# A change to a kernel

A Trainium2 kernel in raw Bass. Each change is traced through the code before it is run; then its result is given, and at the end why.

## The inputs

From the reference program:

~~~python
kernel_name = 'mk_macaron_d2_jaxref_r8_ed6a13'
~~~

The reference program's inputs, by name, type and shape:

~~~text
L0_attn_x: float32 [4, 256, 256]
L0_attn_Wq: float32 [2048, 256]
L0_attn_Wk: float32 [512, 256]
L0_attn_Wv: float32 [512, 256]
L0_attn_Wo: float32 [256, 2048]
L0_ffn_w_gate_up: float32 [2048, 256]
L0_ffn_w_down: float32 [256, 1024]
L1_attn_W_qkv: float32 [768, 256]
L1_attn_W_o: float32 [256, 256]
L1_ffn_gate_w: float32 [8, 256]
L1_ffn_w_gate: float32 [8, 256, 176]
L1_ffn_w_up: float32 [8, 256, 176]
L1_ffn_w_down: float32 [8, 176, 256]
L1_ffn_sw_gate: float32 [256, 704]
L1_ffn_sw_up: float32 [256, 704]
L1_ffn_sw_down: float32 [704, 256]
L1_ffn_shared_gate_w: float32 [256, 1]
~~~

## The kernel

This version passes the check below. Parts that the changes do not touch are left out, as marked.

~~~python
import math
from contextlib import ExitStack
import concourse.bass as bass
from concourse import mybir
P = 128
D = 256
KD = D // P
NB = 4
S = 256
TOK = NB * S
TT = TOK // P
HALF = TOK // 2
TPH = HALF // P
UPH = 2
INTER = 1024
JF = INTER // P
E, I_EXP, I_SH = 8, 176, 704
JM = -(-(E * I_EXP + I_SH) // P)
GATES = E + 1
GLU = 3 * D
H0, KV0 = 16, 4
GRP = H0 // KV0
SC0 = P ** -0.5
NS0 = 2 * H0
RU = KV0 + H0
# ... lines 26 to 30 left out
EPS = 1e-5
SX = 2.0 ** 6
SW = 2.0 ** 10
SH = 2.0 ** 5
SQ = 2.0 ** 4
SP = 2.0 ** 10
SR = 2.0 ** 8
A_N, B_N, C_N, D_N = GLU + D, 4 * D, GLU, D
F32, F16, BF16 = mybir.dt.float32, mybir.dt.float16, mybir.dt.bfloat16
ALU = mybir.AluOpType
ACT = mybir.ActivationFunctionType
AX = mybir.AxisListType
PASSES = ((0, 0), (0, 1), (1, 0))
def macaron(nc, x_in, wa_in, wb_in, wc_in, wd_in, wg_in, rope0_in, rope1_in, mask_in, idf_in,
# ... lines 45 to 47 left out
    with ctx:
        def sb(name, shape, dt):
            return ctx.enter_context(nc.sbuf_tensor(name, shape, dt))
        def sem(name):
            return ctx.enter_context(nc.semaphore(name))
        WA = sb("WA", [P, A_N * (JF + 1)], F32)
        WB = sb("WB", [P, B_N * (JF + 1)], F32)
        WC = sb("WC", [P, C_N * (JM + 1)], F32)
        WD = WB[:, 0:D_N * 9]
        WA16 = WA[:, 0:A_N * JF].bitcast(F16).rearrange("p (c s n) -> p c s n", c=JF, s=2)
# ... lines 58 to 60 left out
        WGR = sb("WGR", [P, KD, 16], F32)
        WGS = sb("WGS", [P, 2, KD, 16], F16)
        X = sb("X", [P, TT, D], F32)
        XT = sb("XT", [P, 2, KD, TOK], F16)
        XN = sb("XN", [P, 2, 2, D], F32)
        BST = sb("BST", [P, NB, 2, 6], F32)
        MV = sb("MV", [P, NB, 2, 2], F32)
        RSTD = sb("RSTD", [P, NB, 2, 2], F32)
        NHALF = sb("NHALF", [P, 2], F32)
# ... lines 70 to 73 left out
        KVR = sb("KVR", [P, NK0 + 2 * TT * KV0 * P], F16)
        KT0 = KVR[:, 0:NK0].rearrange("p (s g t) -> p s g t", s=2, g=KV0)
        V0 = KVR[:, NK0:].rearrange("p (s t n) -> p s t n", s=2, t=TT)
        KZ1 = KVR[:, 0:H1 * HALF].rearrange("p (h t) -> p h t", h=H1)
        QT1 = KVR[:, H1 * HALF:].rearrange("p (h t) -> p h t", t=HALF)
        ARENA = sb("ARENA", [P, 3584], F32)
# ... lines 80 to 83 left out
        HH = ARENA[:, 0:1024].bitcast(F16).rearrange("p (a s n) -> p a s n", a=2, s=2)
# ... lines 85 to 87 left out
        RC = ARENA[:, 2048:2560].rearrange("p (a t e f) -> p a t e f", a=2, t=TPH, e=E)
        RL = ARENA[:, 2560:2624].rearrange("p (t n) -> p t n", t=TPH)
        RE = ARENA[:, 2624:3136].rearrange("p (a t n) -> p a t n", a=8, t=TPH)
        CMB = sb("CMB", [P, TPH, P], F16)
        CBT = sb("CBT", [P, 2, HALF], F16)
        ST = sb("ST", [P, 2, 4, 2], F32)
# ... lines 94 to 99 left out
        MASK = sb("MASK", [P, P], BF16)
        IDH = sb("IDH", [P, P], F16)
        IDB = sb("IDB", [P, P], BF16)
        IDF = sb("IDF", [P, P], F32)
        ZERO = sb("ZERO", [P, P], F16)
        SWT = sb("SWT", [P, 1], F32)
        LNSP = sb("LNSP", [P, 1], F32)
        TRI = sb("TRI", [P, E, E], F32)
        SEL = sb("SEL", [P, JM * P], F16)
        PS = ctx.enter_context(nc.psum_tensor("PS", [P, 8, 512], F32))
        GATE, UP, COMB = (4, 7), 5, 6
        QB, OB = 4, 7
# ... lines 112 to 131 left out
        v_in, v_hi, v_lo = sem("v_in"), sem("v_hi"), sem("v_lo")
# ... lines 133 to 144 left out
        def after(eng, semaphore, count):
            if not isinstance(count, int) or count > 0:
                eng.wait_ge(semaphore, count)
        TILES = [JF, JF, JM, JM]
        STEPS = [0, 2 * JF, 4 * JF, 4 * JF + 2 * JM, 4 * JF + 4 * JM]
        GLU_TURN, GLU_OF = [0, 2, 3, 6], [0, 2, 3, 5]
        Y_SCALE = [0.5 / (SH * SW), 1.0 / (SQ * SW), 0.5 / (SH * SW), 0.5 / (SH * SW), 1.0 / (SQ * SW),
                   0.5 / (SH * SW)]
        TURNS = [(n, h) for n in range(5) for h in range(2)] + [(5, 0), (6, 0), (5, 1), (6, 1)]
        NORMS = [t for t in TURNS if t[0] != 5]
        ROUTED = [(3, 0), (3, 1), (6, 0), (6, 1)]
        def turn_count(n, u):
            return UPH * TURNS.index((n, u // UPH)) + u % UPH
        def norm_count(n, u):
            return UPH * NORMS.index((n, u // UPH)) + u % UPH
        def steps_before(f, hf):
            return STEPS[f] + hf * TILES[f]
        def y_ready(eng, phase, u):
            hf = u // UPH
            if phase in GLU_OF:
                f = GLU_OF.index(phase)
                eng.wait_ge(down_done, steps_before(f, hf) + TILES[f])
            elif phase == 1:
                eng.wait_ge(proj_done, NS0 * hf + NS0 - 1 + u % UPH)
            else:
                eng.wait_ge(proj1_done, u + 1)
        def weights(f):
            return WA16 if f < 2 else WC16
        def y_tiles(u):
            return PS[:, u, :].rearrange("p (t n) -> p t n", t=2)
        def split_a(j):
            return j, WA[:, ds((j + 1) * A_N, A_N)], WA16[:, j, 0, :], WA16[:, j, 1, :], 1
        def split_b(j):
            raw = WB[:, ds((j + 1) * B_N, B_N)].rearrange("p (h n) -> p h n", h=2)
            return JF + j, raw, WB16[:, ds(2 * j, 2), 0, :], WB16[:, ds(2 * j, 2), 1, :], 1
        def split_c(number, c):
            return number, WC[:, ds((c + 1) * C_N, C_N)], WC16[:, c, 0, :], WC16[:, c, 1, :], 1
        def split_d(j):
            return 3 * JF + 2 * j + 1, WD[:, ds((j + 1) * D_N, D_N)], WD16[:, j, 0, :], WD16[:, j, 1, :], 2
        W_ALL = 5 * JF + 1
        def share(x, i):
            if len(x.shape) == 3:
                return x[:, i, :]
            n = x.shape[1] // 2
            return x[:, i * n:(i + 1) * n]
        def wait_split(eng, count):
            eng.wait_ge(w_lo, count)
            eng.wait_ge(w_lo_pool, count)
        def splits(f, hf, j):
            if (f, hf) == (0, 0):
                return [] if isinstance(j, int) and j >= JF - 2 else [split_a(j + 2)]
            if (f, hf) == (0, 1):
                return [split_b(j)]
            if (f, hf) == (1, 0):
                return [split_c(2 * JF + j, j)]
            if (f, hf) == (1, 1):
                return [split_c(3 * JF + 2 * j, JF + j), split_d(j)]
            if (f, hf) == (2, 0) and isinstance(j, int) and j == 0:
                return [split_c(W_ALL - 1, JM - 1)]
            return []
        HOSTED = {(0, 0): (0, 1), (0, 1): (1, 0), (1, 0): (2, 1), (1, 1): (3, 0), (2, 0): (3, 1),
                  (2, 1): (4, 0), (3, 0): (6, 1), (3, 1): None}
        def run_glu(eng, f, hf, step, side):
            first = 5 if HOSTED[f, hf] in ROUTED else 3
            for j in range(first):
                step(f, hf, j, j % 2)
                side(f, hf, j)
            pairs = (TILES[f] - 1) // 2 - ((f, hf) == (0, 0))
            with eng.Fori((first - 1) // 2, pairs) as pair:
                for e in range(2):
                    step(f, hf, 2 * pair + 1 + e, 1 - e)
            for j in range(2 * pairs + 1, TILES[f]):
                step(f, hf, j, j % 2)
        def lagged(i, x, k, n):
            if isinstance(i, int) and not 0 <= 4 * i + x - k < 4 * n:
                return None
            return (i - 1 if x < k else i), (x - k) % 4
        P0, P1 = H0 // 2, H1 // 4
        N_CONST = 3
        ROUTE_STEPS = 14
        def half_of(q, hf):
            return slice(hf * HALF, (hf + 1) * HALF)
        def odd_bank(hf):
            return 2 * (1 - hf)
        @block.sync
        def _(sp):
            x3 = x_in.rearrange("b (t p) d -> p (b t) d", p=P)
            o3 = out.rearrange("b (t p) d -> p (b t) d", p=P)
            sp.dma_start(X[:, 0:TPH, :], x3[:, 0:TPH, :]).then_inc(dma_x[0], 16)
            sp.dma_start(WA[:, A_N:2 * A_N], wa_in[:, 0:A_N]).then_inc(dma_a[0], 16)
            sp.dma_start(WA[:, 2 * A_N:3 * A_N], wa_in[:, A_N:2 * A_N]).then_inc(dma_a[1], 16)
            sp.dma_start(X[:, TPH:, :], x3[:, TPH:, :]).then_inc(dma_x[1], 16)
            sp.dma_start(WA[:, 3 * A_N:4 * A_N], wa_in[:, 2 * A_N:3 * A_N]).then_inc(dma_a[2], 16)
            sp.dma_start(WA[:, 4 * A_N:5 * A_N], wa_in[:, 3 * A_N:4 * A_N]).then_inc(dma_a[3], 16)
            sp.dma_start(WA[:, 5 * A_N:], wa_in[:, 4 * A_N:]).then_inc(dma_a[4], 16)
            sp.dma_start(WB[:, B_N:], wb_in).then_inc(dma_b[0], 16)
            sp.dma_start(WC[:, C_N:9 * C_N], wc_in[:, 0:8 * C_N]).then_inc(dma_c[0], 16)
            sp.dma_start(WC[:, 9 * C_N:], wc_in[:, 8 * C_N:]).then_inc(dma_c[1], 16)
            sp.wait_ge(proj_done, 2 * NS0)
            sp.dma_start(WD[:, D_N:], wd_in).then_inc(dma_d, 16)
            for u in range(NB):
                sp.wait_ge(x_sum, 5 * NB + u + 1)
                sp.dma_start(o3[:, 2 * u:2 * u + 2, :], X[:, 2 * u:2 * u + 2, :]).then_inc(dma_out, 16)
            sp.wait_ge(dma_out, 16 * NB)
        @block.gpsimd
        def _(pool):
# ... lines 251 to 255 left out
            pl.memset(CMB[:, :, :], 0.0).then_inc(zeroed, 1)
            pl.memset(SWT[:, :], SW).then_inc(zeroed, 1)
            pool.wait_ge(zeroed, 6)
            pl.dma_start(SEL[0:32, :], sel_in).then_inc(dma_sel, 16)
            def turn(n, hf):
                for u in range(UPH * hf, UPH * hf + UPH):
                    c = norm_count(n, u)
                    pool.wait_ge(bn_done, 2 * c + 2)
                    pl.tensor_scalar(RSTD[:, u, 0, :], MV[:, u, :, 1], SX ** -2, EPS * SX ** -2,
                                     ALU.mult, ALU.add).then_inc(var_scaled, 1)
                    pool.wait_ge(var_scaled, c + 1)
                    pl.tensor_tensor(RSTD[:, u, 1, :], RSTD[:, u, 0, :], NHALF[:, :],
                                     ALU.pow).then_inc(rstd_done, 1)
            def split(c, raw, hi, lo, back):
                r = share(raw, 1)
                pool.wait_ge(w_hi, c + 1)
                pl.tensor_tensor(r, r, SWT[:, :].broadcast_to(list(r.shape)), ALU.mult).then_inc(w_scaled, 1)
                pool.wait_ge(w_scaled, c + 1)
                pl.tensor_tensor(share(lo, 1), r, share(hi, 1), ALU.subtract).then_inc(w_lo_pool, 1)
            def glu_step(f, hf, j, a):
                for x in splits(f, hf, j):
                    split(*x)
            def glu_side(f, hf, j):
                if j == 0:
                    turn(*HOSTED[f, hf])
            def rope_sine(r, a):
                pool.wait_ge(rope_swap, 2 * r + 2)
                t2 = T2[:, a, :].rearrange("p (b t) -> p b t", b=2)
                pl.tensor_tensor(t2, t2, ROPE0[:, 1:2, :].broadcast_to([P, 2, S]), ALU.mult).then_inc(rope_sin, 1)
            def rope_add(r, a):
                pool.wait_ge(rope_cos, r + 1)
                pool.wait_ge(rope_sin, r + 1)
                after(pool, rope_lo, r)
                pl.tensor_tensor(T3[:, :], T1[:, a, :], T2[:, a, :], ALU.add).then_inc(rope_sum, 1)
            def step0(hf, p, x):
                st, r = NS0 * hf + 4 * p + x, RU * hf + KV0 + 2 * p
                more, before = not (isinstance(p, int) and p == P0 - 1), not (isinstance(p, int) and p == 0)
                if x == 0 and before:
                    rope_add(r + 1, 1)
                if x == 2 and more:
                    rope_add(r + 2, 0)
                pool.wait_ge(recip_done, st + 1)
                pr = PR0[:, x % 2, :].rearrange("p (q k) -> p q k", q=2)
                rs = ST[:, x % 2, 3, :].rearrange("p (q k) -> p q k", k=1)
                pl.tensor_tensor(pr, pr, rs.broadcast_to([P, 2, S]), ALU.mult).then_inc(norm_done, 1)
                if x % 2 and more:
                    rope_sine(r + 2 + x // 2, x // 2)
            def attention0(hf, n, th):
                for i in range(KV0):
                    rope_sine(RU * hf + i, i % 2)
                    rope_add(RU * hf + i, i % 2)
                turn(n, th)
                for i in range(2):
                    rope_sine(RU * hf + KV0 + i, i % 2)
                    rope_add(RU * hf + KV0 + i, i % 2)
                for x in range(4):
                    step0(hf, 0, x)
                with pool.Fori(1, P0 - 1) as p:
                    for x in range(4):
                        step0(hf, p, x)
                for x in range(4):
                    step0(hf, P0 - 1, x)
            def attention1(hf, n, th):
                for i in range(TPH):
# ... lines 320 to 325 left out
                    pool.wait_ge(qk1_hi, 2 * t + 2)
                    q4 = QK1[:, a, 0:H1, :].rearrange("p h (c s n) -> p h c s n", c=2, s=2)
                    k4 = QK1[:, a, H1:, :].rearrange("p h (s c n) -> p h s c n", c=2, s=2)
                    pl.tensor_tensor(q4[:, :, :, 1, :], t4[:, 0:H1].broadcast_to([P, H1, 2, DH1]),
                                     q4[:, :, :, 0, :], ALU.subtract).then_inc(qk1_lo, 1)
                    pl.tensor_tensor(k4[:, :, 1, :, :], t4[:, H1:].broadcast_to([P, H1, 2, DH1]),
                                     k4[:, :, 0, :, :], ALU.subtract).then_inc(qk1_lo, 1)
                    if i == 1:
                        turn(n, th)
            split(*split_a(0))
            turn(0, 0)
            split(*split_a(1))
            run_glu(pool, 0, 0, glu_step, glu_side)
            run_glu(pool, 0, 1, glu_step, glu_side)
            pool.wait_ge(dma_const, 16 * N_CONST)
            attention0(0, 1, 1)
            attention0(1, 2, 0)
            run_glu(pool, 1, 0, glu_step, glu_side)
            run_glu(pool, 1, 1, glu_step, glu_side)
            run_glu(pool, 2, 0, glu_step, lambda f, hf, j: None)
# ... lines 346 to 363 left out
        def _(act):
# ... lines 365 to 370 left out
            def split(c, raw, hi, lo, back):
                after(act, w_lo, c - back + 1)
                after(act, w_lo_pool, c - back + 1)
                sc.activation(hi, raw, ACT.Copy, scale=SW).then_inc(w_hi, 1)
            def turn_high(n, hf):
                for u in range(UPH * hf, UPH * hf + UPH):
                    act.wait_ge(turned, turn_count(n, u) + 1)
                    sc.activation(XT[:, 0, :, u * S:(u + 1) * S],
                                  PS[:, u, :].rearrange("p (k t) -> p k t", k=KD), ACT.Copy).then_inc(turned_hi, 1)
            def routing(n, hf):
                m = ROUTED.index((n, hf))
                act.wait_ge(route, ROUTE_STEPS * m + 2)
                sc.activation(RE[:, 1, :, 0:E], RE[:, 0, :, 0:E], ACT.Exp).then_inc(route_act, 1)
                sc.activation(RE[:, 1, :, E:GATES], RL[:, :, E:GATES], ACT.Tanh, scale=0.5).then_inc(route_act, 1)
            def glu_step(f, hf, j, a):
                st = steps_before(f, hf) + j
# ... lines 387 to 389 left out
                after(act, gated, st)
                sc.activation(T1[:, 0, :], PS[:, GATE[a], :], ACT.Tanh, scale=0.5 / (SX * SW)).then_inc(tanh_done, 1)
                for x in splits(f, hf, j):
                    split(*x)
# ... lines 394 to 397 left out
                after(act, down_done, st if isinstance(j, int) and j == 0 else st - 1)
                sc.activation(HH[:, a, 0, :], T3[:, :], ACT.Copy).then_inc(hid_hi, 1)
            def glu_side(f, hf, j):
                t = HOSTED[f, hf]
                if t and j == 2:
                    turn_high(*t)
                if t in ROUTED and j == 3:
                    routing(*t)
            def rope_swapped(r, bank, a):
                act.wait_ge(rope_in, r + 1)
                after(act, rope_sum, r - 1)
                lo, hi = slice(0, P // 2), slice(P // 2, P)
                sc.activation(T2[lo, a, :], PS[hi, bank, :], ACT.Copy).then_inc(rope_swap, 1)
                sc.activation(T2[hi, a, :], PS[lo, bank, :], ACT.Copy).then_inc(rope_swap, 1)
            def rope_high(r, hi):
                act.wait_ge(rope_sum, r + 1)
                sc.activation(hi, T3[:, :], ACT.Copy).then_inc(rope_hi, 1)
            def step0(hf, p, x):
                st, r = NS0 * hf + 4 * p + x, RU * hf + KV0 + 2 * p
                more, before = not (isinstance(p, int) and p >= P0 - 1), not (isinstance(p, int) and p in (0, P0))
                if lagged(p, x, 2, P0):
                    act.wait_ge(pt_done, st - 1)
                    after(act, pv_done, st - 3)
                    bank = odd_bank(hf) + 1 if x % 2 else 6
                    sc.activation(PT0[:, x % 2, 0, :], PS[:, bank, :], ACT.Copy, scale=SP).then_inc(pt_hi, 1)
                if lagged(p, x, 0, P0):
                    act.wait_ge(shift_done, st + 1)
                    bank = odd_bank(hf) if x % 2 else 5
                    for qt in range(2):
                        sc.activation(PR0[:, x % 2, qt * S:(qt + 1) * S], PS[:, bank, qt * S:(qt + 1) * S],
                                      ACT.Exp, bias=ST[:, x % 2, 1, qt:qt + 1], scale=SC0 / SQ ** 2,
                                      accum_out=ST[:, x % 2, 2, qt:qt + 1]).then_inc(exp_done, 1)
                if lagged(p, x, 3, P0):
                    act.wait_ge(pv_done, st - 2)
                    sc.activation(OT0[:, 1 - x % 2, 0, :], PS[:, OB, 0:S], ACT.Copy, scale=1 / SP).then_inc(ot_hi, 1)
                if x % 2 and more:
                    rope_swapped(r + 2 + x // 2, QB, x // 2)
                if x == 0 and before:
                    act.wait_ge(scores, st)
                    rope_high(r + 1, QT0[:, 1, 0, :])
                if x == 2 and more:
                    act.wait_ge(scores, st)
                    rope_high(r + 2, QT0[:, 0, 0, :])
            def attention0(hf, n, th):
                r = RU * hf
                for i in range(KV0):
                    rope_swapped(r + i, QB + i % 2, i % 2)
                    if i:
                        rope_high(r + i - 1, KT0[:, 0, i - 1, :])
                    if hf:
                        step0(0, P0, i) if i < 3 else None
                rope_high(r + KV0 - 1, KT0[:, 0, KV0 - 1, :])
                for i in range(TPH):
                    t = TPH * hf + i
                    act.wait_ge(v_in, t + 1)
                    sc.activation(V0[:, 0, t, :], PS[:, 6 + i % 2, :], ACT.Copy, scale=SQ / (SX * SW)).then_inc(v_hi, 1)
                turn_high(n, th)
                for i in range(2):
                    rope_swapped(r + KV0 + i, QB + i, i)
                for i in range(2):
                    rope_high(r + KV0 + i, QT0[:, i, 0, :])
                for x in range(4):
                    step0(hf, 0, x)
                with act.Fori(1, P0 - 1) as p:
                    for x in range(4):
                        step0(hf, p, x)
                for x in range(4):
                    step0(hf, P0 - 1, x)
            def copies1(hf, i):
                t = TPH * hf + i
                act.wait_ge(qk1_turned, t + 1)
                q = PS[:, 6, :].bitcast(F16).rearrange("p (h t) -> p h t", t=P)
                k = PS[P // 2:, 7, :].bitcast(F16).rearrange("p (h t) -> p h t", t=P)
                after(act, pv1_done, NG1 * hf)
                sc.activation(QT1[:, :, i * P:(i + 1) * P], q, ACT.Copy).then_inc(q1_copied, 1)
                act.wait_ge(kz_zero, 2)
                act.wait_ge(k1_copied, t + 1)
                sc.activation(KZ1.rearrange("p (h e) t -> p h e t", e=2)[P // 2:, :, 1, i * P:(i + 1) * P], k,
                              ACT.Copy).then_inc(q1_copied, 1)
            def step1(hf, p, q):
                g = NG1 * hf + 4 * p + q
                if lagged(p, q, 2, P1):
                    act.wait_ge(pt1_done, g - 1)
                    after(act, pv1_done, g - 3)
                    sc.activation(PT1[:, q % 2, 0, :], PS[:, 6:8, :].rearrange("p a n -> p (a n)")[:, 0:768],
                                  ACT.Copy).then_inc(pt1_hi, 1)
                if lagged(p, q, 0, P1):
                    act.wait_ge(shifted1, g + 1)
                    bank = 4 if q % 2 else 2 * hf
                    sc.activation(PR1[:, q % 2, :].rearrange("p (b n) -> p b n", b=2),
                                  PS[:, bank:bank + 2, 0:384], ACT.Exp, bias=LNSP[:, :],
                                  scale=SC1 / SQ ** 2).then_inc(exp1_done, 1)
            def attention1(hf, n, th):
                for i in range(TPH):
                    t, a = TPH * hf + i, i % 2
                    act.wait_ge(v1_in, t + 1)
                    sc.activation(VB1[:, 0, t, :, 0:DH1], PS[:, 4 + a, 0:D].rearrange("p (h n) -> p h n", n=DH1),
                                  ACT.Copy, scale=SQ / (SX * SW)).then_inc(v1_hi, 1)
                    act.wait_ge(rope1_sum, t + 1)
                    if i >= 2:
# ... lines 498 to 501 left out
                    sc.activation(q4[:, :, :, 0, :], t4[:, 0:H1].broadcast_to([P, H1, 2, DH1]),
                                  ACT.Copy).then_inc(qk1_hi, 1)
                    sc.activation(k4[:, :, 0, :, :], t4[:, H1:].broadcast_to([P, H1, 2, DH1]),
                                  ACT.Copy).then_inc(qk1_hi, 1)
                    if i:
                        copies1(hf, i - 1)
# ... lines 508 to 522 left out
            act.wait_ge(dma_wg, 16)
            sc.activation(WGS[:, 0, :, :], WGR[:, :, :], ACT.Copy, scale=SW).then_inc(wg_hi, 1)
            act.wait_ge(dma_a[1], 16)
            split(*split_a(1))
# ... lines 527 to 546 left out
        def _(dve):
            v = nc.vector
            def split(c, raw, hi, lo, back):
                dve.wait_ge(w_hi, c + 1)
                v.scalar_tensor_tensor(share(lo, 0), share(raw, 0), SW, share(hi, 0), ALU.mult,
                                       ALU.subtract).then_inc(w_lo, 1)
            def add_phase(phase, u):
                y_ready(dve, phase, u)
                v.scalar_tensor_tensor(X[:, 2 * u:2 * u + 2, :], y_tiles(u), Y_SCALE[phase],
                                       X[:, 2 * u:2 * u + 2, :], ALU.mult, ALU.add).then_inc(x_sum, 1)
            def turn_stats(n, hf):
                phase = n - 1 if n < 5 else 4
                for u in range(UPH * hf, UPH * hf + UPH):
                    c = norm_count(n, u)
                    if n:
                        add_phase(phase, u)
                        dve.wait_ge(x_sum, phase * NB + u + 1)
                    else:
                        dve.wait_ge(dma_x[hf], 16)
                    for t in range(2):
                        v.bn_stats(BST[:, u, t, :], X[:, 2 * u + t, :]).then_inc(bn_half, 1)
                    dve.wait_ge(bn_half, 2 * c + 2)
                    for t in range(2):
                        v.bn_aggr(MV[:, u, t, :], BST[:, u, t, :]).then_inc(bn_done, 1)
            def turn_norm(n, hf):
                for u in range(UPH * hf, UPH * hf + UPH):
                    dve.wait_ge(rstd_done, norm_count(n, u) + 1)
                    for t in range(2):
                        v.tensor_scalar(XN[:, u % 2, t, :], X[:, 2 * u + t, :], MV[:, u, t, 0:1],
                                        RSTD[:, u, 1, t:t + 1], ALU.subtract, ALU.mult).then_inc(xn_done, 1)
            def turn_low(n, hf):
                for u in range(UPH * hf, UPH * hf + UPH):
                    dve.wait_ge(turned_hi, turn_count(n, u) + 1)
                    v.tensor_tensor(XT[:, 1, :, u * S:(u + 1) * S], PS[:, u, :].rearrange("p (k t) -> p k t", k=KD),
                                    XT[:, 0, :, u * S:(u + 1) * S], ALU.subtract).then_inc(turned_lo, 1)
            made = [0]
            def link(ins):
                made[0] += 1
                ins.then_inc(route, 1)
                dve.wait_ge(route, made[0])
            def per_expert(x):
                return x.broadcast_to([P, TPH, E])
# ... lines 589 to 618 left out
            def routing_turned(n, hf):
                dve.wait_ge(cmb_turned, ROUTED.index((n, hf)) + 1)
                v.tensor_copy(CBT[:, hf, :], PS[:, 2 * hf + 1, 0:HALF // 2].bitcast(F16)).then_inc(cbt_done, 1)
# ... lines 622 to 641 left out
            def glu_side(f, hf, j):
                t = HOSTED[f, hf]
                if t is None:
                    if j == 1:
                        add_phase(5, 0)
                        add_phase(5, 1)
                    return
                if j < 3:
                    (turn_stats, turn_norm, turn_low)[j](*t)
                if t in ROUTED and j >= 3:
                    (routing_ranks, routing_weights)[j - 3](*t)
            def glu(f, hf):
                run_glu(dve, f, hf, glu_step, glu_side)
                if HOSTED[f, hf] in ROUTED:
                    routing_turned(*HOSTED[f, hf])
            def rope_cosine(r, bank, a):
                dve.wait_ge(rope_swap, 2 * r + 2)
                after(dve, rope_sum, r - 1)
                v.tensor_tensor(T1[:, a, :].rearrange("p (b t) -> p b t", b=2),
                                PS[:, bank, :].rearrange("p (b t) -> p b t", b=2),
                                ROPE0[:, 0:1, :].broadcast_to([P, 2, S]), ALU.mult).then_inc(rope_cos, 1)
            def rope_low(r, lo, hi):
                dve.wait_ge(rope_hi, r + 1)
                v.tensor_tensor(lo, T3[:, :], hi, ALU.subtract).then_inc(rope_lo, 1)
            def step0(hf, p, x):
                st, r = NS0 * hf + 4 * p + x, RU * hf + KV0 + 2 * p
                more, before = not (isinstance(p, int) and p >= P0 - 1), not (isinstance(p, int) and p in (0, P0))
                if lagged(p, x, 0, P0):
                    dve.wait_ge(scores, st + 1)
                    bank = odd_bank(hf) if x % 2 else 5
                    v.tensor_reduce(ST[:, x % 2, 0, :], PS[:, bank, :].rearrange("p (q k) -> p q k", q=2),
                                    AX.X, ALU.max).then_inc(max_done, 1)
                    dve.wait_ge(max_done, st + 1)
                    v.tensor_scalar(ST[:, x % 2, 1, :], ST[:, x % 2, 0, :], -SC0 / SQ ** 2, None,
                                    ALU.mult).then_inc(shift_done, 1)
                if x == 0 and before:
                    rope_cosine(r + 1, QB, 1)
                if x == 2 and more:
                    rope_cosine(r + 2, QB, 0)
                if x == 1 and before:
                    rope_low(r + 1, QT0[:, 1, 1, :], QT0[:, 1, 0, :])
                if x == 3 and more:
                    rope_low(r + 2, QT0[:, 0, 1, :], QT0[:, 0, 0, :])
                if lagged(p, x, 2, P0):
                    dve.wait_ge(pt_hi, st - 1)
                    bank = odd_bank(hf) + 1 if x % 2 else 6
                    v.scalar_tensor_tensor(PT0[:, x % 2, 1, :], PS[:, bank, :], SP, PT0[:, x % 2, 0, :], ALU.mult,
                                           ALU.subtract).then_inc(pt_lo, 1)
                if lagged(p, x, 0, P0):
                    dve.wait_ge(exp_done, 2 * st + 2)
                    v.reciprocal(ST[:, x % 2, 3, :], ST[:, x % 2, 2, :]).then_inc(recip_done, 1)
                if lagged(p, x, 3, P0):
                    dve.wait_ge(ot_hi, st - 2)
                    v.scalar_tensor_tensor(OT0[:, 1 - x % 2, 1, :], PS[:, OB, 0:S], 1 / SP, OT0[:, 1 - x % 2, 0, :],
                                           ALU.mult, ALU.subtract).then_inc(ot_lo, 1)
            def attention0(hf, n, th):
                r = RU * hf
                for i in range(KV0):
                    rope_cosine(r + i, QB + i % 2, i % 2)
                    if i:
                        rope_low(r + i - 1, KT0[:, 1, i - 1, :], KT0[:, 0, i - 1, :])
                    if hf:
                        step0(0, P0, i) if i < 3 else None
                rope_low(r + KV0 - 1, KT0[:, 1, KV0 - 1, :], KT0[:, 0, KV0 - 1, :])
                for i in range(TPH):
                    t = TPH * hf + i
                    dve.wait_ge(v_hi, t + 1)
                    v.scalar_tensor_tensor(V0[:, 1, t, :], PS[:, 6 + i % 2, :], SQ / (SX * SW), V0[:, 0, t, :],
                                           ALU.mult, ALU.subtract).then_inc(v_lo, 1)
                    if i == 1:
                        turn_stats(n, th)
                turn_norm(n, th)
                turn_low(n, th)
                for i in range(2):
                    rope_cosine(r + KV0 + i, QB + i, i)
                for i in range(2):
                    rope_low(r + KV0 + i, QT0[:, i, 1, :], QT0[:, i, 0, :])
                for x in range(4):
                    step0(hf, 0, x)
                with dve.Fori(1, P0 - 1) as p:
                    for x in range(4):
                        step0(hf, p, x)
                for x in range(4):
                    step0(hf, P0 - 1, x)
            def copies1(hf, i):
                t = TPH * hf + i
                dve.wait_ge(qk1_turned, t + 1)
                dve.wait_ge(kz_zero, 2)
                after(dve, pv1_done, NG1 * hf)
                k = PS[0:P // 2, 7, :].bitcast(F16).rearrange("p (h t) -> p h t", t=P)
                v.tensor_copy(KZ1.rearrange("p (h e) t -> p h e t", e=2)[0:P // 2, :, 0, i * P:(i + 1) * P],
                              k).then_inc(k1_copied, 1)
            def step1(hf, p, q):
                g = NG1 * hf + 4 * p + q
                a = q % 2
                if lagged(p, q, 0, P1):
# ... lines 738 to 743 left out
                    v.tensor_scalar(MB1[:, a, :], ST[:, a, 0:2, :].rearrange("p q b -> p (q b)"), -1.0, None,
                                    ALU.mult).then_inc(shift1_done, 1)
                if lagged(p, q, 2, P1):
                    dve.wait_ge(pt1_hi, g - 1)
                    v.tensor_tensor(PT1[:, a, 1, :], PS[:, 6:8, :].rearrange("p a n -> p (a n)")[:, 0:768],
                                    PT1[:, a, 0, :], ALU.subtract).then_inc(pt1_lo, 1)
                if item := lagged(p, q, 3, P1):
                    a = 1 - a
# ... lines 752 to 755 left out
                    v.tensor_tensor(O1S[:, TPH * hf:TPH * hf + 4, ds((4 * item[0] + item[1]) * DH1, DH1)], o[:, :, 0:DH1],
                                    R1[:, a, :].rearrange("p (t n) -> p t n", n=1).broadcast_to([P, 4, DH1]),
                                    ALU.mult).then_inc(o1_done, 1)
            def attention1(hf, n, th):
                for i in range(TPH):
# ... lines 761 to 830 left out
        def _(pe):
            te = nc.tensor
            def product(dst, left, right, first=True, last=True):
                for n, (a, b) in enumerate(PASSES):
                    ins = te.matmul(dst, left(a), right(b), start=first and n == 0, stop=last and n == 2,
                                    skip_group_check=True)
                return ins
            def turn(n, hf):
                for u in range(UPH * hf, UPH * hf + UPH):
                    if n == 5:
                        pe.wait_ge(o1_done, NG1 * (hf + 1))
                    else:
                        pe.wait_ge(xn_done, 2 * norm_count(n, u) + 2)
                    for t in range(2):
                        for k in range(KD):
                            src = O1S[:, 2 * u + t, k * P:(k + 1) * P] if n == 5 else XN[:, u % 2, t, k * P:(k + 1) * P]
                            ins = te.transpose(PS[:, u, k * S + t * P:k * S + (t + 1) * P], src, IDF[:, :])
                    ins.then_inc(turned, 1)
            def clear(hf):
                for u in range(UPH * hf, UPH * hf + UPH):
                    te.matmul(PS[:, u, :], ZERO[:, :], SEL[:, 0:512], start=True, stop=False, skip_group_check=True)
            def route_logits(n, hf):
                pe.wait_ge(turned_lo, turn_count(n, UPH * hf + 1) + 1)
                if (n, hf) == (3, 0):
                    pe.wait_ge(wg_lo, 1)
                for t in range(TPH):
                    tok = slice((TPH * hf + t) * P, (TPH * hf + t + 1) * P)
                    for k in range(KD):
                        ins = product(PS[:, 2 * hf, t * 16:(t + 1) * 16], lambda s: XT[:, s, k, tok],
                                      lambda s: WGS[:, s, k, :], k == 0, k == KD - 1)
                ins.then_inc(logits, 1)
            def route_turn(n, hf):
                m = ROUTED.index((n, hf))
                pe.wait_ge(route, ROUTE_STEPS * (m + 1))
                for t in range(TPH):
                    ins = te.transpose(PS[:, 2 * hf + 1, :].bitcast(F16)[:, t * P:(t + 1) * P], CMB[:, t, :], IDH[:, :])
                ins.then_inc(cmb_turned, 1)
            def down(f, hf, j, a, st):
                pe.wait_ge(hid_lo, st + 1)
                w = weights(f)
                for t in range(TPH):
                    ins = product(y_tiles(UPH * hf + t // 2)[:, t % 2, :], lambda s: HH[:, a, s, t * P:(t + 1) * P],
                                  lambda s: w[:, j, s, 2 * D:3 * D], first=False, last=False)
                ins.then_inc(down_done, 1)
            def last_down(f, hf):
                j = TILES[f] - 1
                down(f, hf, j, j % 2, steps_before(f, hf) + j)
# ... lines 878 to 912 left out
                def side(f, hf, j):
                    t = HOSTED[f, hf]
                    if t and j == 2:
                        turn(*t)
                    if t in ROUTED and j == 3:
                        route_logits(*t)
# ... lines 919 to 921 left out
            def queries(hf, h, bank, r, read):
                pe.wait_ge(rope_cos, read)
                for k in range(KD):
                    ins = product(PS[:, bank, :], lambda s: WB16[:, h, s, k * P:(k + 1) * P],
                                  lambda s: XT[:, s, k, hf * HALF:(hf + 1) * HALF], k == 0, k == KD - 1)
                ins.then_inc(rope_in, 1)
            def step0(hf, p, x):
                st, r = NS0 * hf + 4 * p + x, RU * hf + KV0 + 2 * p
                a = x % 2
                if lagged(p, x, 0, P0):
                    g = p // (GRP // 2)
                    if x % 2 == 0:
                        pe.wait_ge(rope_lo, r + x // 2 + 1)
                    after(pe, exp_done, 2 * st - 2)
                    bank = odd_bank(hf) if a else 5
                    for qt in range(2):
                        q0 = a * S + qt * P
                        ins = product(PS[:, bank, qt * S:(qt + 1) * S], lambda s: QT0[:, x // 2, s, q0:q0 + P],
                                      lambda s: KT0[:, s, g, a * S:(a + 1) * S], True, qt == 1)
                        if qt == 0:
                            te.matmul(PS[:, bank, P:S], IDB[:, :], MASK[:, :], start=False, stop=True,
                                      skip_group_check=True)
                    ins.then_inc(scores, 1)
                if lagged(p, x, 2, P0):
                    pe.wait_ge(norm_done, st - 1)
                    after(pe, pt_lo, st - 3)
                    bank = odd_bank(hf) + 1 if a else 6
                    for qt in range(2):
                        for kt in range(2):
                            ins = te.transpose(PS[:, bank, kt * S + qt * P:kt * S + (qt + 1) * P],
                                               PR0[:, a, qt * S + kt * P:qt * S + (kt + 1) * P], IDF[:, :])
                    ins.then_inc(pt_done, 1)
                if item := lagged(p, x, 3, P0):
                    pp, xx = item
                    g = pp // (GRP // 2)
                    pe.wait_ge(pt_lo, st - 2)
                    after(pe, ot_lo, st - 3)
                    for kt in range(2):
                        ins = product(PS[:, OB, 0:S], lambda s: V0[:, s, TPH * hf + 2 * (xx % 2) + kt, ds(g * P, P)],
                                      lambda s: PT0[:, xx % 2, s, kt * S:(kt + 1) * S], kt == 0, kt == 1)
                    ins.then_inc(pv_done, 1)
                if item := lagged(p, x, 4, P0):
                    pp, xx = item
                    pe.wait_ge(ot_lo, st - 3)
                    for t in range(2):
                        ins = product(y_tiles(UPH * hf + xx % 2)[:, t, :], lambda s: OT0[:, xx % 2, s, t * P:(t + 1) * P],
                                      lambda s: WB16[:, 2 * pp + xx // 2, s, D:2 * D], False, False)
                    ins.then_inc(proj_done, 1)
                if x % 2 == 0 and not (isinstance(p, int) and p >= P0 - 1):
                    queries(hf, 2 * p + 2 + x // 2, QB, r + 2 + x // 2, r + 2 + x // 2)
            def attention0(hf, n, th):
                r = RU * hf
                tok = slice(hf * HALF, (hf + 1) * HALF)
                pe.wait_ge(turned_lo, turn_count(1, UPH * hf + 1) + 1)
                for i in range(KV0):
                    after(pe, rope_cos, r + i - 1)
                    for k in range(KD):
                        ins = product(PS[:, QB + i % 2, :], lambda s: WA16[:, i, s, GLU + k * P:GLU + (k + 1) * P],
                                      lambda s: XT[:, s, k, tok], k == 0, k == KD - 1)
                    ins.then_inc(rope_in, 1)
                    if hf:
                        step0(0, P0, i)
                    elif i == 0:
                        last_down(0, 1)
                for i in range(TPH):
                    t = TPH * hf + i
                    if i >= 2:
                        pe.wait_ge(v_lo, t - 1)
                    for k in range(KD):
                        ins = product(PS[:, 6 + i % 2, :].rearrange("p (c n) -> p c n", c=2),
                                      lambda s: XT[:, s, k, t * P:(t + 1) * P],
                                      lambda s: WA16[:, 4 + 2 * k:6 + 2 * k, s, GLU:], k == 0, k == KD - 1)
                    ins.then_inc(v_in, 1)
                if hf == 0:
                    wait_split(pe, 2 * JF)
                for i in range(2):
                    queries(hf, i, QB + i, r + KV0 + i, r + KV0)
                turn(n, th)
                clear(hf)
                pe.wait_ge(turned_lo, turn_count(n, UPH * th + 1) + 1)
                for x in range(4):
                    step0(hf, 0, x)
                with pe.Fori(1, P0 - 1) as p:
                    for x in range(4):
                        step0(hf, p, x)
                for x in range(4):
                    step0(hf, P0 - 1, x)
            def turn_qk(hf, i):
                t, a = TPH * hf + i, i % 2
                pe.wait_ge(qk1_lo, 2 * t + 2)
                after(pe, q1_copied, 2 * t)
                for x in range(H1):
                    src = QK1[:, a, :, :].rearrange("p h n -> p (h n)")[:, x * P:(x + 1) * P]
                    dst = PS[:, 6 if x < H1 // 2 else 7, :].bitcast(F16)
                    y = x % (H1 // 2)
                    ins = te.transpose(dst[:, y * P:(y + 1) * P], src, IDH[:, :])
                ins.then_inc(qk1_turned, 1)
# ... lines 1019 to 1108 left out
            def left_down(f, hf):
                return lambda: None, lambda: last_down(f, hf)
            def last_steps0():
                step0(1, P0, 1)
                step0(1, P0, 2)
                step0(1, P0, 3)
# ... lines 1115 to 1133 left out
    def feats(w):
        return np.stack([w[:P], w[P:]], axis=1)
    def glu(gate, up, down):
        n = -(-gate.shape[1] // P) * P
        g, u, d = np.zeros((D, n), np.float32), np.zeros((D, n), np.float32), np.zeros((n, D), np.float32)
        g[:, :gate.shape[1]], u[:, :gate.shape[1]], d[:gate.shape[1]] = gate, up, down
        return [np.concatenate([feats(g[:, c:c + P]).reshape(P, D), feats(u[:, c:c + P]).reshape(P, D),
                                d[c:c + P]], axis=1) for c in range(0, n, P)]
# ... lines 1142 to 1159 left out
    scale = f(SQ / (SX * SW))
    def angles(n, half):
        inv = f(1.0) / np.power(f(10000.0), (np.arange(0, 2 * half, 2, dtype=f) / f(2 * half)))
        return np.repeat(np.arange(n, dtype=f)[:, None] * inv[None, :], 2, axis=1)
# ... lines 1164 to 1179 left out
def kernel(**inputs):
# ... lines 1181 to 1187 left out
    for name, a in zip(names, [t["L0_attn_x"]] + _pack(np, t) + _tables(np)):
        a = np.ascontiguousarray(a)
        arrays[name + "_dram"] = a
        args.append(nc.dram_tensor(name + "_dram", a.shape, mybir.dt.from_np(a.dtype), kind="ExternalInput").ap())
    args.append(nc.dram_tensor("out_dram", (NB, S, D), F32, kind="ExternalOutput").ap())
# ... lines 1193 to 1195 left out
~~~

## The check

Each version is built for the chip and then run in the instruction-level simulator with its race detector on. The run must end, and the outputs must be finite and agree with the reference within bounds. A version can fail by a data race, a semaphore race, a deadlock, NaN or inf, wrong values, a read of memory that it has not written, or a refusal by the build. The simulator fills memory that was never written with NaN and refuses most reads of bytes that still belong to an earlier tile.

## Change 1, to the kernel above

~~~diff
--- before.py
+++ after.py
@@ -226,6 +226,8 @@
             return slice(hf * HALF, (hf + 1) * HALF)
         def odd_bank(hf):
             return 2 * (1 - hf)
+        def value_bank(hf, i):
+            return 2 * hf + i if i < 2 else 4 + i
         @block.sync
         def _(sp):
             x3 = x_in.rearrange("b (t p) d -> p (b t) d", p=P)
@@ -301,13 +303,15 @@
                 if x % 2 and more:
                     rope_sine(r + 2 + x // 2, x // 2)
             def attention0(hf, n, th):
-                for i in range(KV0):
+                for i in range(KV0 + 2):
+                    if i == KV0:
+                        rope_add(RU * hf + i - 1, 1)
                     rope_sine(RU * hf + i, i % 2)
-                    rope_add(RU * hf + i, i % 2)
-                turn(n, th)
-                for i in range(2):
-                    rope_sine(RU * hf + KV0 + i, i % 2)
-                    rope_add(RU * hf + KV0 + i, i % 2)
+                    if i not in (0, KV0):
+                        rope_add(RU * hf + i - 1, 1 - i % 2)
+                    if i == (3 if hf else 2):
+                        turn(n, th)
+                rope_add(RU * hf + KV0 + 1, 1)
                 for x in range(4):
                     step0(hf, 0, x)
                 with pool.Fori(1, P0 - 1) as p:
@@ -332,8 +336,8 @@
                                      k4[:, :, 0, :, :], ALU.subtract).then_inc(qk1_lo, 1)
                     if i == 1:
                         turn(n, th)
+            turn(0, 0)
             split(*split_a(0))
-            turn(0, 0)
             split(*split_a(1))
             run_glu(pool, 0, 0, glu_step, glu_side)
             run_glu(pool, 0, 1, glu_step, glu_side)
@@ -440,20 +444,31 @@
                     rope_high(r + 2, QT0[:, 0, 0, :])
             def attention0(hf, n, th):
                 r = RU * hf
+                def value_high(i):
+                    t = TPH * hf + i
+                    act.wait_ge(v_in, t + 1)
+                    sc.activation(V0[:, 0, t, :], PS[:, value_bank(hf, i), :], ACT.Copy,
+                                  scale=SQ / (SX * SW)).then_inc(v_hi, 1)
                 for i in range(KV0):
                     rope_swapped(r + i, QB + i % 2, i % 2)
                     if i:
                         rope_high(r + i - 1, KT0[:, 0, i - 1, :])
-                    if hf:
-                        step0(0, P0, i) if i < 3 else None
+                    if hf and i < 3:
+                        step0(0, P0, i)
+                    if not hf and i >= 2:
+                        value_high(i - 2)
+                if hf:
+                    value_high(0)
+                    value_high(1)
                 rope_high(r + KV0 - 1, KT0[:, 0, KV0 - 1, :])
-                for i in range(TPH):
-                    t = TPH * hf + i
-                    act.wait_ge(v_in, t + 1)
-                    sc.activation(V0[:, 0, t, :], PS[:, 6 + i % 2, :], ACT.Copy, scale=SQ / (SX * SW)).then_inc(v_hi, 1)
+                value_high(2)
+                rope_swapped(r + KV0, QB, 0)
+                value_high(3)
+                if hf:
+                    rope_swapped(r + KV0 + 1, QB + 1, 1)
                 turn_high(n, th)
-                for i in range(2):
-                    rope_swapped(r + KV0 + i, QB + i, i)
+                if not hf:
+                    rope_swapped(r + KV0 + 1, QB + 1, 1)
                 for i in range(2):
                     rope_high(r + KV0 + i, QT0[:, i, 0, :])
                 for x in range(4):
@@ -554,9 +569,9 @@
                 y_ready(dve, phase, u)
                 v.scalar_tensor_tensor(X[:, 2 * u:2 * u + 2, :], y_tiles(u), Y_SCALE[phase],
                                        X[:, 2 * u:2 * u + 2, :], ALU.mult, ALU.add).then_inc(x_sum, 1)
-            def turn_stats(n, hf):
+            def turn_stats(n, hf, units=range(UPH)):
                 phase = n - 1 if n < 5 else 4
-                for u in range(UPH * hf, UPH * hf + UPH):
+                for u in (UPH * hf + i for i in units):
                     c = norm_count(n, u)
                     if n:
                         add_phase(phase, u)
@@ -696,24 +711,33 @@
                                            ALU.mult, ALU.subtract).then_inc(ot_lo, 1)
             def attention0(hf, n, th):
                 r = RU * hf
+                def value_low(i):
+                    t = TPH * hf + i
+                    dve.wait_ge(v_hi, t + 1)
+                    v.scalar_tensor_tensor(V0[:, 1, t, :], PS[:, value_bank(hf, i), :], SQ / (SX * SW),
+                                           V0[:, 0, t, :], ALU.mult, ALU.subtract).then_inc(v_lo, 1)
                 for i in range(KV0):
                     rope_cosine(r + i, QB + i % 2, i % 2)
                     if i:
                         rope_low(r + i - 1, KT0[:, 1, i - 1, :], KT0[:, 0, i - 1, :])
-                    if hf:
-                        step0(0, P0, i) if i < 3 else None
+                    if hf and i < 3:
+                        step0(0, P0, i)
+                    if not hf:
+                        turn_stats(n, th, (i,)) if i < 2 else value_low(i - 2)
+                if hf:
+                    turn_stats(n, th)
+                    value_low(0)
+                    value_low(1)
+                turn_norm(n, th)
                 rope_low(r + KV0 - 1, KT0[:, 1, KV0 - 1, :], KT0[:, 0, KV0 - 1, :])
-                for i in range(TPH):
-                    t = TPH * hf + i
-                    dve.wait_ge(v_hi, t + 1)
-                    v.scalar_tensor_tensor(V0[:, 1, t, :], PS[:, 6 + i % 2, :], SQ / (SX * SW), V0[:, 0, t, :],
-                                           ALU.mult, ALU.subtract).then_inc(v_lo, 1)
-                    if i == 1:
-                        turn_stats(n, th)
-                turn_norm(n, th)
+                value_low(2)
+                rope_cosine(r + KV0, QB, 0)
+                value_low(3)
+                if hf:
+                    rope_cosine(r + KV0 + 1, QB + 1, 1)
                 turn_low(n, th)
-                for i in range(2):
-                    rope_cosine(r + KV0 + i, QB + i, i)
+                if not hf:
+                    rope_cosine(r + KV0 + 1, QB + 1, 1)
                 for i in range(2):
                     rope_low(r + KV0 + i, QT0[:, i, 1, :], QT0[:, i, 0, :])
                 for x in range(4):
@@ -972,6 +996,13 @@
             def attention0(hf, n, th):
                 r = RU * hf
                 tok = slice(hf * HALF, (hf + 1) * HALF)
+                def values(i):
+                    t = TPH * hf + i
+                    for k in range(KD):
+                        ins = product(PS[:, value_bank(hf, i), :].rearrange("p (c n) -> p c n", c=2),
+                                      lambda s: XT[:, s, k, t * P:(t + 1) * P],
+                                      lambda s: WA16[:, 4 + 2 * k:6 + 2 * k, s, GLU:], k == 0, k == KD - 1)
+                    ins.then_inc(v_in, 1)
                 pe.wait_ge(turned_lo, turn_count(1, UPH * hf + 1) + 1)
                 for i in range(KV0):
                     after(pe, rope_cos, r + i - 1)
@@ -983,20 +1014,19 @@
                         step0(0, P0, i)
                     elif i == 0:
                         last_down(0, 1)
-                for i in range(TPH):
-                    t = TPH * hf + i
-                    if i >= 2:
-                        pe.wait_ge(v_lo, t - 1)
-                    for k in range(KD):
-                        ins = product(PS[:, 6 + i % 2, :].rearrange("p (c n) -> p c n", c=2),
-                                      lambda s: XT[:, s, k, t * P:(t + 1) * P],
-                                      lambda s: WA16[:, 4 + 2 * k:6 + 2 * k, s, GLU:], k == 0, k == KD - 1)
-                    ins.then_inc(v_in, 1)
+                    else:
+                        values(i - 1)
+                for i in range(0 if hf else KV0 - 1, TPH):
+                    values(i)
                 if hf == 0:
                     wait_split(pe, 2 * JF)
-                for i in range(2):
-                    queries(hf, i, QB + i, r + KV0 + i, r + KV0)
+                queries(hf, 0, QB, r + KV0, r + KV0 - 1)
+                if hf:
+                    queries(hf, 1, QB + 1, r + KV0 + 1, r + KV0)
                 turn(n, th)
+                if not hf:
+                    queries(hf, 1, QB + 1, r + KV0 + 1, r + KV0)
+                pe.wait_ge(v_lo, TPH * (hf + 1))
                 clear(hf)
                 pe.wait_ge(turned_lo, turn_count(n, UPH * th + 1) + 1)
                 for x in range(4):
~~~

### Trace

1. The diff, hunk by hunk.
 - `value_bank(hf, i)`: new; hf 0 gives PSUM banks 0, 1, 6, 7; hf 1 gives 2, 3, 6, 7.
 - Pool `attention0`: the sine runs one item ahead of the add; `turn` moves inside the loop (T1, T2, T3, `rope_sin`, `rope_sum`).
 - Pool start: `turn(0, 0)` precedes `split(*split_a(0))`.
 - ACT `attention0`: `value_high` calls interleaved; `rope_swapped` of queries 0 and 1 moved.
 - DVE `turn_stats` gains `units`; DVE `attention0` is reordered (`v_lo`, `bn_done`, `rope_cos`).
 - PE `attention0`: `values` interleaved, the `v_lo` wait inside the loop removed, `v_lo >= TPH*(hf+1)` added before `clear`, queries split around `turn`, first `read` lowered by one.

2. Banks 0 and 1 for hf 0. Could an earlier reader still hold them? They last held the transposes of turn (1,0). PE starts with `pe.wait_ge(turned_lo, turn_count(1, UPH * hf + 1) + 1)`, and each `turned_lo` follows `turned_hi`, so both readers are done. `values(0)` comes after K1, `values(1)` after K2, `values(2)` (bank 6) after K3, then `values(3)` (bank 7). Bank 7 served the GLU; `last_down(0, 1)` waits for the last `hid_lo` before it. Four distinct banks, so the removed `v_lo` wait protected no reuse that still exists here.

3. Banks 2 and 3 for hf 1. The half-0 tail used them: scores in 2, transposes in 3. PE runs `step0(0, P0, 0..3)` before any value. At x=1 it waits `norm_done >= 32`, which follows the exp of step 31, hence bank 2's readers are finished. At x=2 it waits `pt_lo >= 32`, closing bank 3 and bank 6. At x=3 it waits `ot_lo >= 32`, closing bank 7. The projection sums for half 0 live in banks 0 and 1, untouched by these values.

4. Later overwrites of the values. `clear(0)` writes banks 0, 1 and `clear(1)` writes 2, 3. The new line waits `v_lo >= 4` or `>= 8`; DVE makes exactly four per half. The same wait covers bank 6 (first transpose at x=2) and bank 7 (`OB` at x=3). `turn` writes banks 2, 3 for hf 0 and 0, 1 for hf 1, never the value banks of that half. The matmul with `start=True` clears bits of its own bank only, and each value product spans a whole bank.

5. Query banks. Query 0 goes to bank 4 with `read = r + KV0 - 1`, so `rope_cos >= 3` for hf 0. Bank 4 last held K2, index 2, whose cosine is the third increment and itself waits for the swap. That is sufficient. Query 1 in bank 5 waits `rope_cos >= 4`, covering K3. For hf 1 the numbers are 23 and 24. Then the first scores overwrite bank 5 after `rope_lo >= 5`: is cosine 5 complete by then? DVE issues `rope_cosine(r+KV0+1)` before `rope_low(r+KV0)`; the DVE queue is strict FIFO. `rope_low` 4 also needs `rope_hi` 5, which ACT issues after swap 5. The next in-loop query waits `rope_cos >= 6`. Bank 5 is closed.

6. Pool order for hf 0: sine0; sine1, add0; sine2, add1, turn; sine3, add2; add3, sine4; sine5, add4; add5. Buffers: add index k uses a = k%2: add0 uses `1 - 1 % 2 = 0`, add1 uses 1, add3 is called with 1, add4 with `1 - 5 % 2 = 0`, add5 with 1. Six adds, no omission. T2 slot 0 is rewritten by swap 2 only after `rope_sum >= 1`; T1 has the same guard. T3 is guarded by `after(pool, rope_lo, r)`.

7. Does the hf 0 order deadlock? Sine1 needs swap1, which needs no add. Swap2 needs add0, issued before sine2. ACT `rope_high` 1 needs add1, which needs swap2 and cosine 1, `rope_lo` 1; ACT issues swap2 first. Pool `turn(1, 1)` needs `bn_done` of units 2 and 3, which DVE issues at i=0 and 1; these need `down_done >= 16`, made by `last_down(0, 1)` right after K0. DVE low2 needs high2, add2, which follows the turn whose statistics are already issued. Low3 needs add3, whose wait `rope_lo >= 3` is low2. Cosine 4 needs query 0, needing only `rope_cos >= 3`. PE `turn` needs `turn_norm`, issued before low3. ACT swap 5 comes after `turn_high`, matching PE's query 1 after `turn`, and DVE's cosine 5 after `turn_low`. No cycle.

8. The hf 1 order. DVE does its two statistics after low22. Low22 needs add22, and Pool issues add22 before the turn at i=3. Statistics need `proj_done >= 31` and 32, made by PE tail steps 2 and 3; K23 before tail 3 needs `rope_cos >= 22`, already issued. `turn_norm` needs only Pool's turn; then low23 needs add23, right after that turn. PE issues both queries before `turn`; ACT swaps 24 and 25 before `turn_high`, DVE cosines 24 and 25 before `turn_low`. Swap 25 waits `rope_sum >= 24`, met by add23 before sine24. No cycle either.

9. Split statistics. `units=(i,)` gives u = 2, then 3, in the same `norm_count` order, so `bn_half >= 2c+2` and `x_sum >= u+1` keep their meanings. XT: values and queries read the attention's half, `turn_high` writes the other; for hf 1 the half-0 queries precede `turn` on PE and `turned` follows them. V0 is filled per t, `v_hi` before `v_lo`, same counts as before.

10. Pool start. `turn(0, 0)` needs only `bn_done` from DVE. The DVE split waits only for `w_hi`; the first ACT split has no wait on Pool. A block would need DVE to do split 1 before its statistics; the opening DVE lines are left out, so that is not assumed. NHALF is used after `zeroed >= 6`.

11. Weighing. No fault was found. The riskiest access is the values in banks 0 to 3 ahead of `clear` and after the half-0 tail; `pe.wait_ge(v_lo, TPH * (hf + 1))` and the tail waits close it. The unseen opening order on DVE and ACT is the residual doubt. The forecast is that the check passes.

Verdict before the run: it passes the check (chance of passing: 89 in 100).

### Result

The version passed the check.

## Why change 1 passed

A near version deadlocked:

~~~text
DeadlockException: Deadlock detected!
simulate(): machine quiescent with 14 timeline(s) still parked — deadlock:
  Core 0: ACT waits for PL, PL waits for ACT.
  The program has branches, so an instruction said to be still to come may never run.
  Core 0: ACT is stuck at I-1010 (Activation, kernel.py:416): rope_sum (Sem154) is 3 and must be >= 4. PL I-270 (TensorTensor, kernel.py:291) would add 1, but comes 2 instructions after I-266, where PL is stuck; 16 more instructions would add to it.
[cut]
~~~

From that version to this one:

~~~diff
--- before.py
+++ after.py
@@ -305,6 +305,8 @@
             def attention0(hf, n, th):
                 for i in range(KV0 + 2):
+                    if i == KV0:
+                        rope_add(RU * hf + i - 1, 1)
                     rope_sine(RU * hf + i, i % 2)
-                    if i:
+                    if i not in (0, KV0):
                         rope_add(RU * hf + i - 1, 1 - i % 2)
                     if i == (3 if hf else 2):
~~~

The tightest place is the fourth key head on Pool. ACT issues `rope_high(r + KV0 - 1, ...)`, which waits `rope_sum >= 4` in half 0. Only later does it issue `rope_swapped(r + KV0, QB, 0)`, which raises `rope_swap` for item 4 to 10. Pool's `rope_sine` of item 4 waits for that 10. So the add of item 3 must stand before the sine of item 4.

`if i == KV0: rope_add(RU * hf + i - 1, 1)` puts it there, and `if i not in (0, KV0)` avoids a second add. Add 3 itself waits for `rope_lo >= 3`, which DVE's low 2 gives before DVE reaches low 3.

The near version ran sine 4 first. Its message fits: ACT is stuck with `rope_sum` at 3 and needing 4, while the Pool add that would raise it comes 2 instructions after the one where PL is stuck. That Pool instruction is likely the sine of item 4; the cut message does not print its wait. ACT waits for add 3, Pool for swap 4, and each stands behind the other's wait.

The rule comes from the code and the message: a blocked wait holds everything later on its engine's stream. Half 1 has the same shape with items 23 and 24. The moved value banks hold through `pe.wait_ge(v_lo, TPH * (hf + 1))` and the half-0 tail waits.

On a chip. No chip run of this version is shown, and a pass in the simulator leaves that open.

The trace in hindsight. The forecast was right. Step 6 decided it by listing "add3, sine4" in that order, but no step said why the order matters. Step 7 is false at "Cosine 4 needs query 0, needing only `rope_cos >= 3`": cosine 4 waits `rope_swap >= 10`, so it needs ACT's swap 4, which stands behind `rope_high` of item 3 and its `rope_sum >= 4`; query 0 in half 0 also stands behind `wait_split(pe, 2 * JF)`, a count of 16. The conclusion of no cycle holds all the same. The bank counts of steps 2 to 5 recount correctly. Step 10 rested on left-out opening lines of DVE; the pass settles that doubt for the simulator.

To carry over. When a producer's loop is pipelined one item ahead, check at the loop's last item whether the other engine still takes its old order there: if it waits for the current item's result before it feeds the next, the result must be issued before the next item's wait.
